# A change to a kernel

A Trainium2 kernel in raw Bass. Each change is traced through the code before it is run; then its result is given, and at the end why.

## The inputs

From the reference program:

~~~python
kernel_name = 'mk_gnn_preln_d4_gnn_r8_7ad552'
~~~

The reference program's inputs, by name, type and shape:

~~~text
x: float32 [12500, 48]
src: int32 [212500]
dst: int32 [212500]
edge_attr_40: float32 [212500, 40]
edge_weight: float32 [212500]
edge_weight1: float32 [212500, 1]
node_type_119: int32 [12500]
node_vec: float32 [12500]
L1_gnn_W1: float32 [48, 40]
L1_gnn_b1: float32 [48]
L1_gnn_W2: float32 [48, 48]
L1_gnn_b2: float32 [48]
L1_gnn_emb: float32 [119, 32]
L1_gnn_adaptW: float32 [32, 32]
L1_gnn_gamma: float32 [48]
L1_gnn_beta: float32 [48]
~~~

## The kernel

This version passes the check below. Parts that the changes do not touch are left out, as marked.

~~~python
import concourse.bass as bass
from concourse import mybir
from contextlib import ExitStack
N = 12500
C = 48
E = 212500
R = 40
NEL = 119
GE = 32
P = 128
NB_BITS = 7
NB = -(-N // P)
NPAD = NB * P
NBW = NB + 2
G = 4
RING = 4
GB = 2 * RING
U = G * GB
NG = -(-E // (P * U)) * GB
T = NG * G
TURNS = NG // GB
GS = 4
QS = NG // GS
# ... lines 24 to 31 stand in the diff
CT = C + 2
K = 4
TRASH = NPAD
NR = NPAD + P
CLEARS = 24
CLEARED = NR // CLEARS
CLEARED_P = 66
CUTOFF = 6.0
LN_EPS = 1e-5
BIG = 2.0 ** 100
LAYERS = 2
ZB = 7
ZR = 3
PI = 3.141592653589793
def gnn_kernel(nc, x, dst_cols, src_cols, dst_rows, src_rows, w_cols, logit_cols, logit_rows,
               attr_t, type_row, mult, w1_t, b1, w2e, emb, emb_t, adapt_t, gamma, beta, out):
    f32 = mybir.dt.float32
    i32 = mybir.dt.int32
    u16 = mybir.dt.uint16
# ... lines 51 to 54 left out
    ds = bass.ds
    with ExitStack() as ctx:
        def sb(name, shape, dt=f32):
            return ctx.enter_context(nc.sbuf_tensor(name, shape, dt))
        def sem(name):
            return ctx.enter_context(nc.semaphore(name))
# ... lines 61 to 63 left out
        table2 = dram("table2", (NPAD, CS))
        table3 = [dram(f"table3_{k}", (NPAD, C)) for k in range(LAYERS)]
        sums = [dram(f"sums{k}", (NR, CS)) for k in range(K)]
        rows16_dram = dram("rows16_dram", (2, NG, GW), u16)
        hid_dram = dram("hid_dram", (C, NG * GW))
# ... lines 69 to 71 left out
        acc = sb("acc", [P, NBW, CS])
        table = sb("table", [P, NBW, PARTS, CT], bf16)
        embq = table[:, :, :, :].rearrange("p b k c -> p (b k c)")[:, 0:NBW * PARTS * GE].rearrange("p (b k c) -> p b k c", k=PARTS, c=GE)
        scratch = sb("scratch", [P, NB * CS + 16])
        iota = sb("iota", [P, NBW * P], u16)
        dstf = sb("dstf", [P, TI])
        w = sb("w", [P, TI])
        cw = sb("cw", [P, T])
        lg = sb("lg", [P, TI])
        adapt = sb("adapt", [P, G + T])
        srow = sb("srow", [P, TI])
# ... lines 83 to 94 left out
        idx = sb("idx", [P, DEPTH * G], i32)
        rows = sb("rows", [P, RING * G, C0])
        onehot = sb("onehot", [P, G, P], bf16)
        onet = sb("onet", [P, GW], bf16)
        same = sb("same", [P, 2, G, P], bf16)
        drow = sb("drow", [P, 2, GW], u16)
        srcrow = sb("srcrow", [P, 2, GW], u16)
        lrow = sb("lrow", [P, 2, GW])
        attr = [srcrow[0:R, :, :].rearrange("p r e -> p (r e)").bitcast(f32), same[0:R, :, :, :].rearrange("p r u e -> p (r u e)").bitcast(f32)]
        hid = sb("hid", [C + 1, 2, GW])
        gate = sb("gate", [P, 2, G, CS])
        prod = sb("prod", [P, 2, G, CS])
        rest = sb("rest", [P, G, CS])
        parts = sb("parts", [P, 2, G, PARTS, CS], bf16)
# ... lines 109 to 114 left out
        dots = sb("dots", [P, G, GE])
        adaptg = sb("adaptg", [P, G])
        pen = scratch[:, 0:GW]
        junk = scratch[:, GW:2 * GW]
        def ps(name, shape):
            return ctx.enter_context(nc.psum_tensor(name, shape, f32))
        psum_acc = ctx.enter_context(nc.psum_tensor("psum_acc", [P, 2, 512], f32))
        psum_exp = [ps(f"psum_exp{r}", [P, 512]) for r in range(2)]
        psum_mlp = [ps(f"psum_mlp{r}", [P, 512]) for r in range(2)]
        psum_comb = [ps(f"psum_comb{r}", [P, 512]) for r in range(2)]
        zc = scratch[0:NEL, 0:ZR * ZB * P].bitcast(i32).rearrange("p (r n) -> p r n", r=ZR)
        zhot = scratch[0:NEL, ZR * ZB * P:(ZR + 2) * ZB * P].rearrange("p (r n) -> p r n", r=2)
        typec = sb("typec", [P, 1])
        ea = sb("ea", [NEL, 2 * GE])
        embts = sb("embts", [GE, NEL])
        adapts = sb("adapts", [GE, GE])
        stat = sb("stat", [P, 4, NB])
        tbl_flat = table[:, :, :, :].rearrange("p b k c -> p (b k c)").bitcast(f32)
        acc_flat = acc[:, :, :].rearrange("p b c -> p (b c)")
# ... lines 134 to 139 stand in the diff
        embst = tbl_flat[:, -NB * GE:].rearrange("p (b c) -> p b c", c=GE)
        embq32 = acc_flat[:, 0:NB * GE].rearrange("p (b c) -> p b c", c=GE)
        clear = scratch[0:CLEARED_P, -(CLEARED // CLEARED_P * CS):]
        dr_i = h_flat[0:QS, 0:GS * GW].bitcast(i32)
        sr_i = h_flat[0:QS, GS * GW:2 * GS * GW].bitcast(i32)
        rows16 = scratch[0:QS, GS * GW:2 * GS * GW].bitcast(u16).rearrange("q (k e) -> q k e", k=2)
        wk_i = stat[:, :, :].rearrange("p a b -> p (a b)").bitcast(i32)
        def by_partition(t, c):
            return t.rearrange("(p b) c -> p b c", p=P)[:, :, c[0]:c[1]]
        def layernorm_relu(link, nv, s_var, s_std, turn, src, dst, mul=None, room=None, made=None):
            squares = scratch[:, 0:NB * C].rearrange("p (b c) -> p b c", c=C) if room is None else room
            step = NB if room is None else NB // 2
            s, v, r = stat[:, 0, :], stat[:, 1, :], stat[:, 2, :]
            bc = lambda a: a.unsqueeze(2).to_broadcast([P, NB, C])
            link(nv.tensor_reduce(out=s, in_=src, axis=X_AXIS, op=ALU.add))
            link(nv.tensor_scalar(s, s, 1.0 / C, None, ALU.mult))
            link(nv.tensor_tensor(dst, src, bc(s), ALU.subtract))
            for b in range(0, NB, step):
                link(nv.tensor_tensor(squares, dst[:, b:b + step, :], dst[:, b:b + step, :], ALU.mult))
                link(nv.tensor_reduce(out=v[:, b:b + step], in_=squares, axis=X_AXIS, op=ALU.add))
            nv.tensor_scalar(v, v, 1.0 / C, LN_EPS, ALU.mult, ALU.add).then_inc(s_var, 1)
            nv.wait_ge(s_std, turn + 1)
            link(nv.reciprocal(r, stat[:, 3, :]))
            if mul is None:
                for b in range(0, NB, NB // 2):
                    half = dst[:, b:b + NB // 2, :]
                    last = nv.scalar_tensor_tensor(out=half, in0=half, scalar=0.0,
                                                   in1=r[:, b:b + NB // 2].unsqueeze(2).to_broadcast([P, NB // 2, C]),
                                                   op0=ALU.max, op1=ALU.mult)
                    if made is None:
                        link(last)
                    else:
                        last.then_inc(made, 1)
            else:
                link(nv.tensor_tensor(dst, dst, bc(r), ALU.mult))
                link(nv.tensor_tensor(dst, dst, mul.unsqueeze(1).to_broadcast([P, NB, C]), ALU.mult))
        halves = [slice(0, NB // 2), slice(NB // 2, NB)]
        def spread(a, b):
            return a[:, b].unsqueeze(2).to_broadcast([P, NB // 2, C])
# ... lines 179 to 184 left out
        def variance(link, nv, s_squared, s_var, turn, squares):
            v = stat[:, 1, :]
            for r, b in enumerate(halves):
                nv.wait_ge(s_squared, 2 * turn + r + 1)
                link(nv.tensor_reduce(out=v[:, b], in_=squares[:, b, :], axis=X_AXIS, op=ALU.add))
            nv.tensor_scalar(v, v, 1.0 / C, LN_EPS, ALU.mult, ALU.add).then_inc(s_var, 1)
        def square(act, s_centred, s_squared, turn, dst, squares):
            for r, b in enumerate(halves):
                act.wait_ge(s_centred, 2 * turn + r + 1)
# ... lines 194 to 199 left out
        def std(act, s_var, s_std, turn):
            act.wait_ge(s_var, turn + 1)
# ... lines 202 to 209 left out
        def table_out(sp, s_made, s_landed, dram_table, src):
            half = src.shape[1] // 2
            for k in range(2):
                sp.wait_ge(s_made, k + 1)
                sp.dma_start(dram_table.rearrange("(p b) c -> p (b c)", p=P)[:, k * half:(k + 1) * half],
                             src[:, k * half:(k + 1) * half]).then_inc(s_landed, 16)
            sp.wait_ge(s_landed, 32)
        nv = nc.vector
# ... lines 218 to 228 left out
        with nc.Block() as block:
            @block.sync
            def _(sp):
# ... lines 232 to 235 left out
                sp.dma_start(w[:, 0:T], w_cols).then_inc(s_w, 16)
                sp.dma_start(nodes[:, :, :].rearrange("p b c -> p (b c)"), x).then_inc(s_x, 16)
                sp.dma_start(lg[:, 0:T], logit_cols).then_inc(s_lg, 16)
# ... lines 239 to 242 left out
                sp.dma_start(ranges_dram, idx[0:QS, 0:2 * GS]).then_inc(s_rangeout, 16)
                sp.wait_ge(s_rangeout, 16)
                sp.dma_start(ranges[0:1, :], ranges_dram.rearrange("q j -> (q j)").unsqueeze(0)).then_inc(s_rangein, 16)
# ... lines 246 to 268 left out
            def _(dve):
# ... lines 270 to 272 left out
                for columns in (srow, dstf, w, lg):
                    nv.memset(columns[:, T:TI], 0.0)
# ... lines 275 to 278 left out
                nv.tensor_copy(dstf[:, 0:T], int_b)
                link(nv.tensor_scalar(int_c, int_a, NB_BITS, None, ALU.logical_shift_right))
                link(nv.tensor_scalar(int_a, int_a, P - 1, None, ALU.bitwise_and))
                link(nv.scalar_tensor_tensor(out=srow[:, 0:T], in0=int_a, scalar=float(NB), in1=int_c, op0=ALU.mult, op1=ALU.add))
                dve.wait_ge(s_rowints, 32)
                tmp = scratch[0:QS, 0:GS * GW].bitcast(i32)
# ... lines 285 to 296 left out
                pairs = idx[0:QS, 0:2 * GS].rearrange("q (j k) -> q j k", k=2)
# ... lines 298 to 300 left out
        with nc.Block() as block:
# ... lines 302 to 324 left out
            def _(dve):
# ... lines 326 to 333 left out
                room = tbl_flat[:, 0:NB // 2 * C].rearrange("p (b c) -> p b c", c=C)
# ... lines 335 to 337 left out
                link(nv.tensor_scalar(a, w[:, 0:T], -1.0, None, ALU.mult))
                link(nv.tensor_tensor(a, a, w[:, 0:T], ALU.max))
# ... lines 340 to 349 left out
                link(nv.scalar_tensor_tensor(out=c, in0=w[:, 0:T], scalar=CUTOFF, in1=c, op0=ALU.is_lt, op1=ALU.mult))
# ... lines 351 to 355 left out
            def _(pe):
                nc.tensor.matmul(psum_mlp[0][0:NEL, 0:GE], embts[:, :], adapts[:, :], start=True, stop=True).then_inc(s_eamm, 1)
                pe.wait_ge(s_ea, 1)
                for q in range(ZT):
# ... lines 360 to 362 left out
                    for b in range(ZB):
                        last = nc.tensor.matmul(psum_exp[q % 2][:, b * 2 * GE:(b + 1) * 2 * GE],
                                                zhot[:, q % 2, b * P:(b + 1) * P], ea[:, :], start=True, stop=True)
                    last.then_inc(s_zmm, 1)
            @block.scalar
            def _(act):
                for q in range(min(ZR, ZT)):
                    act.dma_start(zc[:, q, :], type_row[0, q * ZB * P:(q + 1) * ZB * P].partition_broadcast(NEL)).then_inc(s_zin[q], 16)
                for q in range(ZT):
# ... lines 372 to 375 left out
                    pv = psum_exp[q % 2][:, 0:ZB * 2 * GE].rearrange("p (b c) -> p b c", c=2 * GE)
                    nc.scalar.copy(embst[:, q * ZB:(q + 1) * ZB, :], pv[:, :, 0:GE])
                    nc.scalar.copy(embq32[:, q * ZB:(q + 1) * ZB, :], pv[:, :, GE:2 * GE]).then_inc(s_zout, 1)
                    if q == 5:
                        std(act, s_var, s_std, 0)
                    if q + ZR < ZT:
                        act.dma_start(zc[:, q % ZR, :], type_row[0, (q + ZR) * ZB * P:(q + ZR + 1) * ZB * P].partition_broadcast(NEL)).then_inc(s_zin[q % ZR], 16)
        s_rows = [sem(f"s_rows{j}") for j in range(RING)]
        s_prod32 = sem("s_prod32")
        s_part0 = sem("s_part0")
        s_rest = sem("s_rest")
        s_part1 = sem("s_part1")
        s_part2 = sem("s_part2")
        s_hot = sem("s_hot")
        s_mm = sem("s_mm")
        s_added = sem("s_added")
        s_onet = sem("s_onet")
        s_exp = sem("s_exp")
        s_pen = sem("s_pen")
        s_wmax = sem("s_wmax")
        s_maxed = sem("s_maxed")
# ... lines 397 to 402 stand in the diff
        wn_dve = nc.vector.alloc_register("dve_window")
        wn_act = nc.scalar.alloc_register("act_window")
        wn_pe = nc.tensor.alloc_register("pe_window")
        before_dve = nc.vector.alloc_register("dve_block_before")
        room_dve = nc.vector.alloc_register("dve_room")
        range_regs = {e: [e.alloc_register(f"range{k}_{n}") for k in range(2 * GB)]
                      for n, e in (("dve", nc.vector), ("pe", nc.tensor), ("act", nc.scalar))}
        def load_ranges(eng, i):
            regs = range_regs[eng]
            eng.load(regs, ranges[0:1, ds(i * (2 * GB), 2 * GB)])
            return [(eng.snap(regs[2 * j], min_val=0, max_val=NB - 1), eng.snap(regs[2 * j + 1], min_val=1, max_val=NB))
                    for j in range(GB)]
        def first_pass(name, src_table, cols, weights):
            s_idx = sem(name + "_idx")
            s_free = sem(name + "_free")
            s_clear = sem(name + "_clear")
            s_zero = sem(name + "_zero")
            s_cleared = sem(name + "_cleared")
            s_bcast = [sem(f"{name}_bcast{r}") for r in range(2)]
# ... lines 422 to 425 left out
            width = src_table.shape[1]
            with nc.Block() as block:
                @block.gpsimd
                def _(pool):
                    def gather(g, j):
                        pool.wait_ge(s_idx, g + 1)
                        pool.sem_inc(s_seen, 1)
                        for u in range(j % RING * G, (j % RING + 1) * G):
                            pool.indirect_dma_start(
                                out=rows[:, u, 0:width], out_offset=None, in_=src_table,
                                in_offset=bass.IndirectOffsetOnAxis(ap=idx[:, u:u + 1], axis=0)).then_inc(s_rows[j % RING], 16)
                    with pool.Fori(0, TURNS) as i:
# ... lines 438 to 441 left out
                def _(sp):
# ... lines 443 to 445 left out
                    def store_hidden(g, par):
                        sp.wait_ge(s_hid, g + 3)
                        sp.sem_inc(s_seen, 1)
                        sp.dma_start(hid_dram[:, ds(g * GW, GW)], hid[0:C, par, :]).then_inc(s_hidout[par], 16)
                    def load_pair(i, peeled):
                        for j in range(2):
                            sp.wait_ge(s_mlp1, i * 2 + (j + 1))
                            sp.sem_inc(s_seen, 1)
                            sp.dma_start(attr[j % 2], attr_t[:, ds((i * 2 + j) * GW, GW)]).then_inc(s_attr[j % 2], 16)
                            sp.wait_ge(s_free, i * 2 + (j + RING - 1))
                            sp.sem_inc(s_seen, 1)
                            sp.dma_start(drow[:, j % 2, :], rows16_dram[0, ds(i * 2 + j, 1), :].squeeze(0).partition_broadcast(P)).then_inc(s_bcast[j % 2], 16)
                            sp.dma_start(lrow[:, j % 2, :], logit_rows[ds(i * 2 + j, 1), :].squeeze(0).partition_broadcast(P)).then_inc(s_bcast[j % 2], 16)
# ... lines 459 to 461 left out
                    for c in range(K):
                        with sp.Fori(1 + c * CLEARS, 1 + (c + 1) * CLEARS) as i:
                            load_pair(i, False)
                            sp.dma_start(sums[c][ds((i - (1 + c * CLEARS)) * CLEARED, CLEARED), :].rearrange("(p r) c -> p (r c)", p=CLEARED_P),
# ... lines 466 to 474 left out
                def _(act):
                    def stage(slot, column):
                        nc.scalar.copy(idx[:, slot * G:(slot + 1) * G], srow[:, ds(column, G)]).then_inc(s_idx, 1)
                    def part0(g, par):
                        act.wait_ge(s_prod32, g + 1)
                        act.sem_inc(s_seen, 1)
                        nc.scalar.copy(parts[:, par, :, 0, 0:cols], prod[:, par, :, 0:cols]).then_inc(s_part0, 1)
                    def part1(g, par):
                        act.wait_ge(s_rest, g + 1)
                        act.sem_inc(s_seen, 1)
                        nc.scalar.copy(parts[:, par, :, 1, 0:cols], rest[:, :, 0:cols]).then_inc(s_part1, 1)
                    def weigh(i, j):
                        act.wait_ge(s_rows[j % RING], i * (GB // RING * 16 * G) + (j // RING + 1) * 16 * G)
                        act.sem_inc(s_seen, 1)
                        for u in range(G):
                            last = nc.scalar.activation(prod[:, j % 2, u, 0:cols], rows[:, j % RING * G + u, 0:cols], ACT.Copy,
                                                        scale=weights[:, ds(i * U + (j * G + u), 1)])
                        last.then_inc(s_prod32, 1)
                    for j in range(AHEAD):
                        stage(j, j * G)
# ... lines 495 to 500 left out
                    with act.Fori(0, TURNS) as i:
                        spans = load_ranges(act, i)
                        for j in range(GB):
                            act.wait_ge(s_bcast[j % 2], i * (16 * GB) + 32 * (j // 2 + 1))
                            act.sem_inc(s_seen, 1)
                            with act.Fori(*spans[j]) as k:
                                win = act.snap(wn_act)
                                act.wait_ge(s_maxed, win)
                                act.sem_inc(s_seen, 1)
                                nc.scalar.activation(pen[:, :], drow[:, j % 2, :], ACT.Abs, scale=BIG, bias=far[:, ds(k, 1)]).then_inc(s_pen, 1)
# ... lines 511 to 513 left out
                            nc.scalar.copy(adapt[:, ds(i * U + j * G, G)], adaptg[:, :])
                            stage((j + AHEAD) % RING, i * U + (j + AHEAD) * G)
# ... lines 516 to 525 left out
                    nc.scalar.copy(adapt[:, T:T + G], adaptg[:, :])
                @block.vector
                def _(dve):
                    nv.memset(clear, 0.0).then_inc(s_zero, 1)
                    nv.memset(acc_flat, 0.0).then_inc(s_clear, 1)
                    dve.wait_ge(s_clear, 1)
# ... lines 532 to 536 left out
                    def leave(g, par):
                        dve.wait_ge(s_part0, g + 1)
                        nv.tensor_tensor(rest[:, :, 0:cols], prod[:, par, :, 0:cols], parts[:, par, :, 0, 0:cols], ALU.subtract).then_inc(s_rest, 1)
                    def part2(g, par):
                        dve.wait_ge(s_part1, g + 1)
                        nv.tensor_tensor(parts[:, par, :, 2, 0:cols], rest[:, :, 0:cols], parts[:, par, :, 1, 0:cols], ALU.subtract).then_inc(s_part2, 1)
                    leave(0, 0)
                    with dve.Fori(0, TURNS) as i:
                        spans = load_ranges(dve, i)
                        for j in range(GB):
# ... lines 547 to 550 left out
                            with dve.Fori(*spans[j]) as k:
                                win = dve.snap(wn_dve)
                                nv.tensor_tensor(onehot[:, :, :], iota[:, ds(k * P, P)].unsqueeze(1).to_broadcast([P, G, P]),
                                                 dstf[:, ds(i * U + j * G, G)].unsqueeze(2).to_broadcast([P, G, P]),
                                                 ALU.is_equal).then_inc(s_hot, 1)
                                dve.wait_ge(s_exp, win)
                                dve.sem_inc(s_seen, 1)
                                nv.tensor_scalar(onet[:, :], drow[:, j % 2, :], node[:, ds(k, 1)], None, ALU.is_equal).then_inc(s_onet, 1)
                                dve.wait_ge(s_pen, win)
                                dve.wait_ge(s_maxed, win)
                                dve.sem_inc(s_seen, 1)
                                nv.tensor_tensor_reduce(out=junk, in0=lrow[:, j % 2, :], in1=pen[:, :], scale=1.0, scalar=-BIG,
                                                        op0=ALU.subtract, op1=ALU.max, accum_out=wmax[:, :]).then_inc(s_wmax, 1)
                                dve.wait_ge(s_added, win)
                                dve.wait_ge(s_mm, win)
                                nv.tensor_tensor(acc[:, ds(k, 1), 0:cols].rearrange("p b c -> p (b c)"), acc[:, ds(k, 1), 0:cols].rearrange("p b c -> p (b c)"),
                                                 psum_acc[:, 0, 0:cols], ALU.add).then_inc(s_added, 1)
                                dve.wait_ge(s_wmax, win)
                                nv.tensor_tensor(segmax[:, ds(k, 1)], segmax[:, ds(k, 1)], wmax[:, :],
# ... lines 570 to 572 left out
                            pq = psum_exp[j % 2][:, 0:G * GE].rearrange("p (g c) -> p g c", c=GE)
                            dve.wait_ge(s_closed, g + 1)
                            for u in range(G):
                                last = nv.tensor_tensor_reduce(out=dots[:, u, :], in0=rows[:, j % RING * G + u, C:C0], in1=pq[:, u, :], scale=1.0,
                                                               scalar=0.0, op0=ALU.mult, op1=ALU.add,
                                                               accum_out=adaptg[:, u:u + 1])
                            last.then_inc(s_free, 1)
                @block.tensor
                def _(pe):
                    pe.sem_inc(s_mlp1, 2)
                    pe.reg_mov(wn_pe, 1)
                    with pe.Fori(0, TURNS) as i:
                        spans = load_ranges(pe, i)
                        for j in range(GB):
# ... lines 587 to 593 left out
                            nc.tensor.matmul(psum_exp[j % 2][:, 0:G * GE], zeros[0:1, 0:P], zeros[0:1, 0:G * GE],
                                             start=True, stop=False)
                            pe.wait_ge(s_part2, g + 1)
                            pe.sem_inc(s_seen, 1)
                            with pe.Fori(*spans[j]) as k:
                                win = pe.snap(wn_pe)
                                pe.wait_ge(s_hot, win)
                                for u in range(G):
                                    for q in range(PARTS):
                                        last = nc.tensor.matmul(psum_acc[:, 0, 0:cols], onehot[:, u, :], parts[:, j % 2, u, q, 0:cols],
                                                                start=(u == 0 and q == 0), stop=(u == G - 1 and q == PARTS - 1))
                                last.then_inc(s_mm, 1)
                                pe.wait_ge(s_onet, win)
                                for u in range(G):
                                    for q in range(PARTS):
                                        last = nc.tensor.matmul(psum_exp[j % 2][:, u * GE:(u + 1) * GE], onet[:, u * P:(u + 1) * P],
                                                                embq[:, ds(k, 1), q, :].rearrange("p b c -> p (b c)"),
                                                                start=False, stop=False)
                                last.then_inc(s_exp, 1)
# ... lines 613 to 661 stand in the diff
                    dve.reg_mov(before_dve, NB)
                    def keep(win, s_made):
                        k = dve.snap(before_dve, min_val=0, max_val=NB)
                        block_acc = total[:, ds(k, 1), 0:cols].rearrange("p b c -> p (b c)")
                        dve.wait_ge(s_kept, win)
                        dve.wait_ge(s_picked, win + 1)
                        nv.tensor_tensor(block_acc, block_acc,
# ... lines 669 to 689 stand in the diff
                    if order == 0:
                        pe.sem_inc(s_picked, 2)
# ... lines 692 to 704 stand in the diff
                                                            hot[:, j % 2, u, :], ring[:, j * G + u, 0:cols],
                                                            start=(u == 0), stop=(u == G - 1))
                                last.then_inc(s_picked, 1)
                                pe.reg_add(wn_pe, wn_pe, 1)
        first_pass("l0", table0, C, w)
        s_var1 = sem("s_var1"); s_std1 = sem("s_std1"); s_centred1 = sem("s_centred1"); s_squared1 = sem("s_squared1")
        s_hm = sem("s_hm"); s_high = sem("s_high"); s_left = sem("s_left"); s_middle = sem("s_middle")
        hm = scratch[:, 0:NB * C].rearrange("p (b c) -> p b c", c=C)
        left1 = acc[:, 0:NB, 0:C]
        with nc.Block() as block:
            @block.vector
            def _(dve):
                link = chain(dve, "s_epi0_chain")
                for b in halves:
                    link(nv.tensor_tensor(nodes[:, b, :], nodes[:, b, :], acc[:, b, 0:C], ALU.add))
                centre(link, nv, s_centred1, nodes[:, :, :], h[:, :, :])
                variance(link, nv, s_squared1, s_var1, 0, hm)
                link(nv.memset(table[:, NB:NBW, :, :], 0.0))
                link(nv.tensor_tensor(adapt[:, G:], adapt[:, G:], cw[:, :], ALU.mult))
# ... lines 724 to 732 left out
                small = stat[:, 0, :].unsqueeze(2)
                split(link, table[:, 0:NB, :, C:C + 1], multc[:, :].unsqueeze(2), small)
                split(link, table[:, 0:NB, :, C + 1:CT], segmax[:, 0:NB].unsqueeze(2), small)
# ... lines 736 to 739 left out
            def _(act):
                square(act, s_centred1, s_squared1, 0, h[:, :, :], hm)
                std(act, s_var1, s_std1, 0)
                for r, b in enumerate(halves):
                    act.wait_ge(s_hm, r + 1)
                    nc.scalar.copy(table[:, b, 0, 0:C], hm[:, b, :]).then_inc(s_high, 1)
                for r, b in enumerate(halves):
                    act.wait_ge(s_left, r + 1)
                    nc.scalar.copy(table[:, b, 1, 0:C], left1[:, b, :]).then_inc(s_middle, 1)
# ... lines 749 to 764 left out
        with nc.Block() as block:
            @block.sync
            def _(sp):
                with sp.Fori(0, TURNS) as i:
                    for j in range(GB):
# ... lines 770 to 772 left out
                        sp.dma_start(hid[0:C, j % 2, :], hid_dram[:, ds(g * GW, GW)]).then_inc(s_hidin[j % 2], 16)
                        sp.wait_ge(s_msg, g + 1)
                        sp.sem_inc(s_seen, 1)
                        sp.dma_start(drow[:, j % 2, :], rows16_dram[0, ds(g, 1), :].squeeze(0).partition_broadcast(P)).then_inc(s_in[j % 2], 16)
                        sp.dma_start(srcrow[:, j % 2, :], rows16_dram[1, ds(g, 1), :].squeeze(0).partition_broadcast(P)).then_inc(s_in[j % 2], 16)
# ... lines 778 to 780 left out
            def _(dve):
# ... lines 782 to 790 left out
                def turn(i, peeled):
                    spans = load_ranges(dve, i)
                    for j in range(GB):
# ... lines 794 to 797 left out
                        with dve.Fori(*spans[j]) as k:
                            win = dve.snap(wn1_dve)
                            dve.wait_ge(s_exp1, win)
                            dve.sem_inc(s_seen, 1)
                            nv.tensor_scalar(onet[:, :], drow[:, j % 2, :], node[:, ds(k, 1)], None, ALU.is_equal).then_inc(s_onet1, 1)
# ... lines 803 to 806 left out
                        for u in range(G):
                            nv.tensor_scalar(same[:, j % 2, u, :], srcrow[:, j % 2, u * P:(u + 1) * P],
                                             srow[:, ds(i * U + (j * G + u), 1)], None, ALU.is_equal).then_inc(s_same, 1)
# ... lines 810 to 813 left out
                        for u in range(G):
                            nv.tensor_tensor_reduce(out=onehot[:, u, 0:P], in0=same[:, j % 2, u, :], in1=lower[:, :], scale=1.0, scalar=0.0,
# ... lines 816 to 819 left out
                        nv.scalar_tensor_tensor(out=dmp[:, :], in0=srow[:, ds(i * U + j * G, G)], scalar=trash[:, 0:1],
# ... lines 821 to 823 left out
                        ph = psum_exp[j % 2][:, 0:G * CT].rearrange("p (g c) -> p g c", c=CT)
                        nv.tensor_tensor(lg[:, ds(i * U + j * G, G)], lg[:, ds(i * U + j * G, G)], ph[:, :, C + 1], ALU.subtract)
                        dve.wait_ge(s_gate, g + 3)
                        nv.tensor_tensor(prod[:, j % 2, :, :], gate[:, j % 2, :, :], ph[:, :, 0:CS], ALU.mult).then_inc(s_msg, 1)
                        dve.wait_ge(s_dmp, g + 1)
                        dve.wait_ge(s_landed, g + (RING - 1))
                        nv.tensor_tensor(idx[:, j % RING * G:(j % RING + 1) * G], srow[:, ds(i * U + j * G, G)], dmp[:, :],
                                         ALU.subtract).then_inc(s_idx1, 1)
                turn(0, True)
                with dve.Fori(1, TURNS) as i:
                    turn(i, False)
# ... lines 835 to 837 left out
            def _(pe):
                pe.sem_inc(s_mlp, 2)
                pe.reg_mov(wn1_pe, 1)
                def second_layer(i, j):
# ... lines 842 to 845 left out
                    for u in range(G):
                        last = nc.tensor.matmul(psum_mlp[j % 2][:, u * C:(u + 1) * C], hid[:, j % 2, u * P:(u + 1) * P], w2s[:, :],
                                                start=True, stop=True)
                    last.then_inc(s_mlp, 1)
                def combine(g, par):
# ... lines 851 to 853 left out
                    for u in range(G):
                        for q in range(PARTS):
                            last = nc.tensor.matmul(psum_comb[par][:, u * CS:(u + 1) * CS], same[:, par, u, :], parts[:, par, u, q, :],
                                                    start=(q == 0), stop=(q == PARTS - 1))
                    last.then_inc(s_comb, 1)
                def turn(i, peeled):
                    spans = load_ranges(pe, i)
                    for j in range(GB):
                        g = i * GB + j
                        pe.wait_ge(s_msg, g + 1)
                        nc.tensor.matmul(psum_exp[j % 2][:, 0:G * CT], zeros[0:1, 0:P], zeros[0:1, 0:G * CT], start=True, stop=False)
                        with pe.Fori(*spans[j]) as k:
                            win = pe.snap(wn1_pe)
                            pe.wait_ge(s_onet1, win)
                            for u in range(G):
                                for q in range(PARTS):
                                    last = nc.tensor.matmul(psum_exp[j % 2][:, u * CT:(u + 1) * CT], onet[:, u * P:(u + 1) * P],
                                                            table[:, ds(k, 1), q, :].rearrange("p b c -> p (b c)"),
                                                            start=False, stop=False)
                            last.then_inc(s_exp1, 1)
                            pe.reg_add(wn1_pe, wn1_pe, 1)
                        nc.tensor.matmul(psum_exp[j % 2][:, 0:G * CT], zeros[0:1, 0:P], zeros[0:1, 0:G * CT], start=False,
# ... lines 876 to 880 left out
                turn(0, True)
                with pe.Fori(1, TURNS) as i:
                    turn(i, False)
                combine(NG - 1, (NG - 1) % 2)
            @block.scalar
            def _(act):
                act.sem_inc(s_out, 2)
                act.sem_inc(s_gate, 2)
                def part0(g, par):
                    act.wait_ge(s_msg, g + 3)
                    act.sem_inc(s_seen, 1)
                    nc.scalar.copy(parts[:, par, :, 0, :], prod[:, par, :, :]).then_inc(s_p0, 1)
                def part1(g, par):
                    act.wait_ge(s_r, g + 1)
                    act.sem_inc(s_seen, 1)
                    nc.scalar.copy(parts[:, par, :, 1, :], rest[:, :, :]).then_inc(s_p1, 1)
                def hand_over(g, slot):
# ... lines 898 to 900 left out
                    nc.scalar.activation(rows[:, slot * G:(slot + 1) * G, 0:CS],
                                         psum_comb[slot % 2][:, 0:G * CS].rearrange("p (g c) -> p g c", c=CS), ACT.Copy).then_inc(s_out, 1)
                def turn(i, peeled):
                    for j in range(GB):
# ... lines 905 to 909 left out
                        for u in range(G):
                            t = i * U + (j * G + u)
                            last = nc.scalar.activation(gate[:, j % 2, u, 0:C], psum_mlp[j % 2][:, u * C:(u + 1) * C], ACT.Identity,
                                                        scale=cw[:, ds(t, 1)], bias=adapt[:, ds(t + G, 1)])
                        last.then_inc(s_gate, 1)
# ... lines 915 to 919 left out
                turn(0, True)
                with act.Fori(1, TURNS) as i:
                    turn(i, False)
# ... lines 923 to 925 left out
            def _(pool):
                pool.sem_inc(s_landed, RING)
                def turn(i, peeled):
                    for j in range(GB):
# ... lines 930 to 934 left out
                        for u in range(j * G, (j + 1) * G):
                            c, slot = u % K, u % (RING * G)
                            if u >= K or not peeled:
                                pool.wait_ge(s_scat[c], i * (16 * U // K) + 16 * (u // K))
                                pool.sem_inc(s_seen, 1)
                            pool.indirect_dma_start(out=sums[c], out_offset=bass.IndirectOffsetOnAxis(ap=idx[:, slot:slot + 1], axis=0),
                                                    in_=rows[:, slot, 0:CS], in_offset=None, compute_op=ALU.add).then_inc(s_scat[c], 16)
                        pool.sem_inc(s_landed, 1)
                turn(0, True)
                with pool.Fori(1, TURNS) as i:
                    turn(i, False)
                for c in range(K):
                    pool.wait_ge(s_scat[c], 16 * T // K)
# ... lines 948 to 951 left out
        n49 = NB * CS
        half49 = n49 // 2
        flat_acc = acc_flat[:, 0:n49]
        def copy_room(c, r):
            if c == 3:
                return tbl_flat[:, n49:n49 + half49] if r == 0 else tbl_flat[:, 0:half49]
            return (acc_flat, tbl_flat, scratch)[c][:, r * half49:(r + 1) * half49]
        t2 = tbl_flat[:, 0:n49].rearrange("p (b c) -> p b c", c=CS)
        sq2 = scratch[:, 0:NB * C].rearrange("p (b c) -> p b c", c=C)
        agg = acc[:, 0:NB, 0:C]
        with nc.Block() as block:
            @block.sync
            def _(sp):
# ... lines 965 to 969 left out
                table_out(sp, s_t2, s_t2out, table2, tbl_flat[:, 0:n49])
            @block.vector
            def _(dve):
# ... lines 973 to 975 left out
                link(nv.tensor_tensor(nodes[:, :, :], nodes[:, :, :], betab[:, :].unsqueeze(1).to_broadcast([P, NB, C]), ALU.add))
                for r, b in enumerate(halves):
# ... lines 978 to 984 left out
                    link(nv.tensor_scalar(tot, acc[:, b, C], 1e-8, None, ALU.max))
# ... lines 986 to 990 left out
                link(nv.memset(t2[:, :, C:CS], 1.0))
                dve.wait_ge(s_std2, 1)
                link(nv.reciprocal(stat[:, 2, :], stat[:, 3, :]))
                for b in halves:
                    link(nv.tensor_tensor(agg[:, b, :], agg[:, b, :], spread(stat[:, 2, :], b), ALU.mult))
                    link(nv.tensor_tensor(agg[:, b, :], agg[:, b, :], gammab[:, :].unsqueeze(1).to_broadcast([P, NB // 2, C]), ALU.mult))
                    link(nv.tensor_tensor(nodes[:, b, :], nodes[:, b, :], agg[:, b, :], ALU.add))
                centre(link, nv, s_centred2, nodes[:, :, :], t2[:, :, 0:C])
                variance(link, nv, s_squared2, s_var2, 1, sq2)
                dve.wait_ge(s_std2, 2)
                link(nv.reciprocal(stat[:, 2, :], stat[:, 3, :]))
                for b in halves:
                    nv.scalar_tensor_tensor(out=t2[:, b, 0:C], in0=t2[:, b, 0:C], scalar=0.0, in1=spread(stat[:, 2, :], b),
                                            op0=ALU.max, op1=ALU.mult).then_inc(s_t2, 1)
            @block.scalar
            def _(act):
                nc.scalar.activation(lg[:, :], lg[:, :], ACT.Exp).then_inc(s_exped, 1)
                square(act, s_centred2, s_squared2, 0, agg, sq2)
                std(act, s_var2, s_std2, 0)
# ... lines 1010 to 1016 stand in the diff
        with nc.Block() as block:
            @block.sync
            def _(sp):
                table_out(sp, s_h3, s_h3out, table3[0], h_flat)
            @block.vector
            def _(dve):
                link = chain(dve, "s_epi2_chain")
                a3 = acc[:, 0:NB, 0:C]
                link(nv.tensor_scalar(stat[:, 0, :], acc[:, 0:NB, C], 1e-30, None, ALU.max))
                link(nv.reciprocal(stat[:, 1, :], stat[:, 0, :]))
                for b in halves:
                    link(nv.tensor_tensor(a3[:, b, :], a3[:, b, :], spread(stat[:, 1, :], b), ALU.mult))
                    nv.tensor_scalar(e3[:, b, :], a3[:, b, :], 0.0, None, ALU.min).then_inc(s_neg, 1)
                for b in halves:
                    link(nv.scalar_tensor_tensor(out=nodes[:, b, :], in0=a3[:, b, :], scalar=0.0, in1=nodes[:, b, :], op0=ALU.max, op1=ALU.add))
                for r, b in enumerate(halves):
                    dve.wait_ge(s_elu, r + 1)
                    link(nv.scalar_tensor_tensor(out=nodes[:, b, :], in0=e3[:, b, :], scalar=-1.0, in1=nodes[:, b, :], op0=ALU.add, op1=ALU.add))
                centre(link, nv, s_centred3, nodes[:, :, :], h[:, :, :])
                variance(link, nv, s_squared3, s_var3, 0, e3)
                dve.wait_ge(s_std3, 1)
                link(nv.reciprocal(stat[:, 2, :], stat[:, 3, :]))
                for b in halves:
                    nv.scalar_tensor_tensor(out=h[:, b, :], in0=h[:, b, :], scalar=0.0, in1=spread(stat[:, 2, :], b),
                                            op0=ALU.max, op1=ALU.mult).then_inc(s_h3, 1)
            @block.scalar
            def _(act):
                for r, b in enumerate(halves):
                    act.wait_ge(s_neg, r + 1)
                    nc.scalar.activation(e3[:, b, :], e3[:, b, :], ACT.Exp).then_inc(s_elu, 1)
                square(act, s_centred3, s_squared3, 0, h[:, :, :], e3)
# ... lines 1048 to 1054 stand in the diff
            def _(sp):
                sp.dma_start(table3[1].rearrange("(p b) c -> p (b c)", p=P), acc_flat[:, 0:NB * C]).then_inc(s_y1out, 16)
                sp.wait_ge(s_y1out, 16)
        def average(dve):
# ... lines 1059 to 1065 stand in the diff
            def _(dve):
                for b in halves:
                    nv.scalar_tensor_tensor(out=nodes[:, b, :], in0=y1[:, b, :], scalar=third, in1=nodes[:, b, :],
                                            op0=ALU.mult, op1=ALU.add).then_inc(s_res, 1)
            @block.sync
            def _(sp):
                for r in range(2):
                    sp.wait_ge(s_res, r + 1)
                    sp.dma_start(out[:, r * NB // 2 * C:(r + 1) * NB // 2 * C], nodes[:, halves[r], :].rearrange("p b c -> p (b c)")).then_inc(s_resout, 16)
                sp.wait_ge(s_resout, 32)
def kernel(x, src, dst, edge_attr_40, edge_weight, edge_weight1, node_type_119, node_vec, L1_gnn_W1, L1_gnn_b1,
           L1_gnn_W2, L1_gnn_b2, L1_gnn_emb, L1_gnn_adaptW, L1_gnn_gamma, L1_gnn_beta):
    import numpy as np
    import concourse.bacc as bacc
    from concourse.bass_utils import run_bass_kernel_spmd
    def padded(a, n, fill=0):
        a = np.asarray(a)
        return np.concatenate([a, np.full((n - a.shape[0],) + a.shape[1:], fill, a.dtype)])
    def node_major(a):
# ... lines 1085 to 1087 left out
    ne = T * P
    last = NPAD - 1
    s, d = padded(src, ne, last), padded(dst, ne, last)
    ew, lgt = padded(edge_weight, ne), padded(np.asarray(edge_weight1)[:, 0], ne)
    arrays = {
        "x": node_major(x),
        "dst_cols": d.reshape(T, P).T, "src_cols": s.reshape(T, P).T,
        "dst_rows": d.reshape(NG, GW), "src_rows": s.reshape(NG, GW),
        "w_cols": ew.reshape(T, P).T, "logit_cols": lgt.reshape(T, P).T, "logit_rows": lgt.reshape(NG, GW),
        "attr_t": padded(edge_attr_40, ne).T,
        "type_row": padded(node_type_119, NPAD).reshape(1, NPAD),
        "mult": node_major(node_vec),
        "w1_t": np.asarray(L1_gnn_W1).T, "b1": np.asarray(L1_gnn_b1).reshape(C, 1),
        "w2e": np.concatenate([np.asarray(L1_gnn_W2).T, np.asarray(L1_gnn_b2).reshape(1, C)]),
        "emb": np.asarray(L1_gnn_emb), "emb_t": np.asarray(L1_gnn_emb).T, "adapt_t": np.asarray(L1_gnn_adaptW).T,
# ... lines 1103 to 1112 left out
~~~

## The check

Each version is built for the chip and then run in the instruction-level simulator with its race detector on. The run must end, and the outputs must be finite and agree with the reference within bounds. A version can fail by a data race, a semaphore race, a deadlock, NaN or inf, wrong values, a read of memory that it has not written, or a refusal by the build. The simulator fills memory that was never written with NaN and refuses most reads of bytes that still belong to an earlier tile.

## Change 1, to the kernel above

~~~diff
--- before.py
+++ after.py
@@ -24,8 +24,8 @@
 GW = G * P
 AHEAD = 3
 DEPTH = GB
-LEAD = DEPTH - 2
-TI = T + LEAD * G
+HALF = GB // 2
+TI = T + U
 PARTS = 3
 C0 = C + GE
 CS = C + 1
@@ -134,6 +134,8 @@
         h_flat = h[:, :, :].rearrange("p b c -> p (b c)")
         ring = tbl_flat[:, 0:DEPTH * G * CS].rearrange("p (s c) -> p s c", c=CS)
         hot = tbl_flat[:, DEPTH * G * CS:DEPTH * G * CS + 2 * GW].rearrange("p (r u e) -> p r u e", r=2, u=G)
+        weight = tbl_flat[:, DEPTH * G * CS + 2 * GW:DEPTH * G * CS + 2 * GW + U]
+        target = [psum_exp[r][:, 0:U] for r in range(2)]
         int_a = tbl_flat[:, 0:T].bitcast(i32)
         int_b = tbl_flat[:, T:2 * T].bitcast(i32)
         int_c = tbl_flat[:, 2 * T:3 * T].bitcast(i32)
@@ -397,6 +399,11 @@
         s_closed = sem("s_closed")
         s_seen = sem("s_seen")
         s_landed_rows = [sem(f"s_landed_rows{j}") for j in range(DEPTH)]
+        s_staged = [sem(f"s_staged{r}") for r in range(2)]
+        s_over = [sem(f"s_over{r}") for r in range(2)]
+        s_weighed = [sem(f"s_weighed{j}") for j in range(DEPTH)]
+        s_reset = sem("s_reset")
+        s_flushed = sem("s_flushed")
         s_spread = sem("s_spread")
         s_picked = sem("s_picked")
         s_kept = sem("s_kept")
@@ -613,49 +620,53 @@
                                 pe.reg_add(wn_pe, wn_pe, 1)
                             nc.tensor.matmul(psum_exp[j % 2][:, 0:G * GE], zeros[0:1, 0:P], zeros[0:1, 0:G * GE],
                                              start=False, stop=True).then_inc(s_closed, 1)
-        def light_pass(order, name, src_table, cols, weights, total, before=None):
-            s_idx = sem(name + "_idx")
-            s_done = sem(name + "_done")
-            s_clear = sem(name + "_clear")
-            s_weighed = sem(name + "_weighed")
-            s_flushed = sem(name + "_flushed")
-            arrived = order * TURNS * 16 * G
+        def light_pass(order, src_table, cols, weights, total, before=None):
+            turns_before = order * TURNS
             with nc.Block() as block:
                 @block.gpsimd
                 def _(pool):
                     with pool.Fori(0, TURNS) as i:
+                        turn = pool.snap(i + (turns_before + 1))
                         for j in range(GB):
-                            pool.wait_ge(s_idx, i * GB + (j + 1))
-                            pool.sem_inc(s_seen, 1)
+                            if j % HALF == 0:
+                                pool.wait_ge(s_staged[j // HALF], turn)
+                                pool.sem_inc(s_seen, 1)
                             for u in range(j * G, (j + 1) * G):
                                 pool.indirect_dma_start(
                                     out=ring[:, u, 0:cols], out_offset=None, in_=src_table,
                                     in_offset=bass.IndirectOffsetOnAxis(ap=idx[:, u:u + 1], axis=0)).then_inc(s_landed_rows[j], 16)
                 @block.scalar
                 def _(act):
-                    def stage(slot, column):
-                        nc.scalar.copy(idx[:, slot * G:(slot + 1) * G], srow[:, ds(column, G)]).then_inc(s_idx, 1)
-                    for j in range(LEAD):
-                        stage(j, j * G)
+                    def stage(half, turn):
+                        slots = slice(half * HALF * G, (half + 1) * HALF * G)
+                        column = turn * U + half * HALF * G
+                        nc.scalar.copy(target[half][:, slots], dstf[:, ds(column, HALF * G)])
+                        nc.scalar.copy(weight[:, slots], weights[:, ds(column, HALF * G)])
+                        nc.scalar.copy(idx[:, slots], srow[:, ds(column, HALF * G)]).then_inc(s_staged[half], 1)
+                    stage(0, 0)
                     with act.Fori(0, TURNS) as i:
+                        turn = act.snap(i + (turns_before + 1))
+                        arrived = act.snap(i * (16 * G) + (turns_before + 1) * (16 * G))
                         for j in range(GB):
-                            act.wait_ge(s_done, i * GB + (j + 1))
-                            act.sem_inc(s_seen, 1)
-                            stage((j + LEAD) % DEPTH, i * U + (j + LEAD) * G)
-                            act.wait_ge(s_landed_rows[j], i * (16 * G) + (arrived + 16 * G))
-                            act.sem_inc(s_seen, 1)
-                            for u in range(G):
-                                last = nc.scalar.activation(ring[:, j * G + u, 0:cols], ring[:, j * G + u, 0:cols], ACT.Copy,
-                                                            scale=weights[:, ds(i * U + (j * G + u), 1)])
-                            last.then_inc(s_weighed, 1)
+                            act.wait_ge(s_landed_rows[j], arrived)
+                            for u in range(j * G, (j + 1) * G):
+                                last = nc.scalar.activation(ring[:, u, 0:cols], ring[:, u, 0:cols], ACT.Copy, scale=weight[:, u:u + 1])
+                            last.then_inc(s_weighed[j], 1)
+                            if j == 1:
+                                act.wait_ge(s_over[1], turn)
+                                act.sem_inc(s_seen, 1)
+                                stage(1, i)
+                            if j == HALF + 1:
+                                act.wait_ge(s_over[0], turn)
+                                act.sem_inc(s_seen, 1)
+                                stage(0, i + 1)
                 @block.vector
                 def _(dve):
                     if before is not None:
                         before(dve)
-                    nv.memset(acc_flat, 0.0).then_inc(s_clear, 1)
-                    nv.memset(psum_acc[:, :, 0:CS], 0.0).then_inc(s_clear, 1)
-                    dve.wait_ge(s_clear, 2)
-                    dve.sem_inc(s_done, 1)
+                    nv.memset(acc_flat, 0.0).then_inc(s_reset, 1)
+                    nv.memset(psum_acc[:, :, 0:CS], 0.0).then_inc(s_reset, 1)
+                    dve.wait_ge(s_reset, 2 * (order + 1))
                     if order == 0:
                         dve.sem_inc(s_kept, 1)
                         dve.reg_mov(wn_dve, 1)
@@ -669,21 +680,27 @@
                                          psum_acc[:, ds((win + 1) & 1, 1), 0:cols].rearrange("p r c -> p (r c)"), ALU.add).then_inc(s_made, 1)
                     with dve.Fori(0, TURNS) as i:
                         spans = load_ranges(dve, i)
+                        turn = dve.snap(i + (turns_before + 1))
                         for j in range(GB):
+                            if j % HALF == 0:
+                                dve.wait_ge(s_staged[j // HALF], turn)
+                                dve.sem_inc(s_seen, 1)
                             dve.reg_mov(room_dve, dve.snap(wn_dve))
                             with dve.Fori(*spans[j]) as k:
                                 win = dve.snap(wn_dve)
                                 dve.wait_ge(s_picked, dve.snap(room_dve))
-                                dve.sem_inc(s_seen, 1)
                                 nv.tensor_tensor(hot[:, j % 2, :, :],
                                                  iota[:, ds(k * P, P)].unsqueeze(1).to_broadcast([P, G, P]),
-                                                 dstf[:, ds(i * U + j * G, G)].unsqueeze(2).to_broadcast([P, G, P]),
+                                                 target[j // HALF][:, j * G:(j + 1) * G].unsqueeze(2).to_broadcast([P, G, P]),
                                                  ALU.is_equal).then_inc(s_spread, 1)
                                 keep(win, s_kept)
                                 dve.reg_mov(before_dve, k)
                                 dve.reg_add(wn_dve, wn_dve, 1)
                                 dve.reg_add(room_dve, wn_dve, 1)
-                            dve.sem_inc(s_done, 1)
+                            if j == 0:
+                                dve.sem_inc(s_over[1], 1)
+                            if j == HALF:
+                                dve.sem_inc(s_over[0], 1)
                     keep(dve.snap(wn_dve), s_flushed)
                 @block.tensor
                 def _(pe):
@@ -692,13 +709,12 @@
                         pe.reg_mov(wn_pe, 1)
                     with pe.Fori(0, TURNS) as i:
                         spans = load_ranges(pe, i)
+                        turn = pe.snap(i + (turns_before + 1))
                         for j in range(GB):
-                            pe.wait_ge(s_weighed, i * GB + (j + 1))
+                            pe.wait_ge(s_weighed[j], turn)
                             pe.sem_inc(s_seen, 1)
                             with pe.Fori(*spans[j]) as k:
                                 win = pe.snap(wn_pe)
-                                pe.wait_ge(s_kept, win)
-                                pe.sem_inc(s_seen, 1)
                                 pe.wait_ge(s_spread, win)
                                 for u in range(G):
                                     last = nc.tensor.matmul(psum_acc[:, ds(win & 1, 1), 0:cols].rearrange("p r c -> p (r c)"),
@@ -1010,7 +1026,7 @@
                 square(act, s_centred2, s_squared2, 1, t2[:, :, 0:C], sq2)
                 std(act, s_var2, s_std2, 1)
                 act.wait_ge(s_exped, 1)
-        light_pass(0, "l2", table2, CS, lg, acc)
+        light_pass(0, table2, CS, lg, acc)
         s_var3 = sem("s_var3"); s_std3 = sem("s_std3"); s_centred3 = sem("s_centred3"); s_squared3 = sem("s_squared3")
         s_neg = sem("s_neg"); s_elu = sem("s_elu"); s_h3 = sem("s_h3"); s_h3out = sem("s_h3out")
         e3 = scratch[:, 0:NB * C].rearrange("p (b c) -> p b c", c=C)
@@ -1048,7 +1064,7 @@
                 std(act, s_var3, s_std3, 0)
         third = 1.0 / (LAYERS + 1)
         y1 = acc_flat[:, 0:NBW * C].rearrange("p (b c) -> p b c", c=C)
-        light_pass(1, "l3a", table3[0], C, w, y1)
+        light_pass(1, table3[0], C, w, y1)
         s_y1out = sem("s_y1out")
         with nc.Block() as block:
             @block.sync
@@ -1059,7 +1075,7 @@
             link = chain(dve, "s_epi3_chain")
             link(nv.tensor_tensor(h[:, :, :], h[:, :, :], y1[:, 0:NB, :], ALU.add))
             link(nv.scalar_tensor_tensor(out=nodes[:, :, :], in0=h[:, :, :], scalar=third, in1=nodes[:, :, :], op0=ALU.mult, op1=ALU.add))
-        light_pass(2, "l3b", table3[1], C, w, y1, average)
+        light_pass(2, table3[1], C, w, y1, average)
         s_res = sem("s_res"); s_resout = sem("s_resout")
         with nc.Block() as block:
             @block.vector
~~~

### Trace

1. Hunks in order.
- Constants: `LEAD` goes, `HALF = GB // 2` = 4, and `TI = T + U`. With NG = 416 and T = 1664, TURNS = 52 and TI goes from 1688 to 1696.
- Views: `weight` is 32 columns of `tbl_flat`; `target[r]` is columns 0:32 of `psum_exp[r]`.
- Semaphores: `s_staged`, `s_over`, `s_weighed[j]`, `s_reset` and `s_flushed` are now made once, shared by the three light passes.
- `light_pass` gpsimd: waits `s_staged[j // HALF]` twice a turn.
- scalar: `stage` copies 16 columns into `target`, `weight` and `idx`; `s_over` gates it.
- vector: `s_reset` counts by pass, `target` replaces `dstf`, `s_over` is incremented after j = 0 and j = 4, and a `s_seen` increment goes.
- tensor: waits `s_weighed[j]`; `pe.wait_ge(s_kept, win)` is removed.
- Three call sites lose the name argument.

2. Space and shapes. `weight` starts at 8*4*49 + 2*512 = 2592 and ends at 2624. `tbl_flat` holds 100*3*50/2 = 7500 floats, so it fits, above `ring` (to 1568) and `hot` (to 2592). The four TI buffers grow by 8 floats each, 128 bytes per partition together. The last `stage(0, i + 1)` at i = 51 reads columns 1664:1680, inside 1696; `nv.memset(columns[:, T:TI], 0.0)` covers them for `srow`, `dstf`, `w` and `lg`.

3. Operands. ACT writes fp32 into PSUM and DVE reads one PSUM input in the `is_equal`; both are legal. `weight[:, u:u + 1]` is a per-partition fp32 scale in SBUF. No gpsimd or DMA access touches PSUM. No refusal appears here.

4. Is `weight` visible to the ACT instruction that reads it? Half 1 is written at j = 1 and read at j = 4 behind `act.wait_ge(s_landed_rows[j], arrived)`. In pass 0 that gather waited on `s_staged[1]`, carried by the last of the three copies. ACT is a strict FIFO, so the chain reaches the weight copy. Closed for pass 0.

5. May `stage(1, i)` overwrite `target[1]` while DVE reads it? The last reader is the hot of j = 7 in turn i-1. DVE increments `s_over[1]` after j = 0 of turn i, where `keep` has run `dve.wait_ge(s_picked, win + 1)`. `s_picked` starts at 2, so this means matmul win-1 is complete, and it had waited on `s_spread` for that hot. The same wait frees `ring` half 1 for new gathers. The old half 1 gathers landed before ACT's waits in turn i-1 passed. Half 0 has the same argument with j = 4 and j = 3. Every span has a first value of at least 0 and an end of at least 1; that each holds a window is suggested by the ranges, whose building lines are partly left out.

6. Does removing the `s_kept` wait expose `psum_acc`? Matmul win writes bank win & 1. `keep(win-1)` reads bank win & 1, and on DVE it precedes hot(win), whose `s_spread` the PE awaits. The Trainium skill gives VectorE a strict FIFO queue, and this hot also sits behind `keep(win-1)` in the datapath. For win = 1 the memset precedes hot(1). No failure is established here.

7. Pass 0 progress. Pool turn 0 needs `s_staged[0]` >= 1, given by `stage(0, 0)`. ACT weighs j = 0 and 1, then waits `s_over[1]` >= 1; DVE j = 0 needs `s_picked` from groups already weighed. ACT at j = 5 waits `s_over[0]` >= 1, which DVE gives after j = 4, with `s_weighed[4]` already up. In a middle turn, i = 20, the wait is 21: `s_staged[0]` reached it through `stage(0, 20)` in turn 19. No cycle.

8. Counts over a whole pass.
- `s_over[0]` and `s_over[1]`: 52 each, matching `turns_before` = 52.
- `s_weighed[j]`: 52. `s_landed_rows[j]`: 52*64, matching `arrived`.
- `s_reset`: 2 per pass, matching `2 * (order + 1)`.
- `s_staged[1]`: one per turn, 52.
- `s_staged[0]`: `stage(0, 0)` before the loop plus `stage(0, i + 1)` for every i from 0 to 51, hence 53.

Is the 53rd accounted for? `turn = pool.snap(i + (turns_before + 1))` with `turns_before = order * TURNS` adds only 52 a pass. The printed body of `light_pass` has no clear of `s_staged`.

9. Pass 1, turn 0. The wait is `s_staged[0]` >= 53, already true from pass 0. Pool issues its indirect DMAs at once, reading `idx[:, 0:1]` onward, while ACT in the same block runs `nc.scalar.copy(idx[:, slots], ...)` for `stage(0, 0)`. No other wait stands between them. Values would also be wrong: the leftover `idx[:, 0:16]` holds the padded columns, node row 0. DVE passes its own `s_staged[0]` >= 53 likewise and may read `target[0]` as ACT writes that bank.

10. Turn 1 of pass 1 needs 54, met by `stage(0, 0)`, not by `stage(0, 1)`. Thus the half 0 gathers of turn 1 no longer follow `s_over[0]`, and may refill `ring` under matmuls still reading it. In pass 2 the count is ahead by two. The increments all come from ACT in order, so the fault is a wait met too early rather than competing increments.

11. The removed `s_seen` increments after some waits carry no data; what else rests on them is not visible.

12. Forecast: pass 0 should run clean. At the opening of the second light pass, the unordered gather read of `idx` against ACT's copy, with `target[0]` beside it, should be reported as a data race on every schedule. Wrong values would only be seen if the race went unreported.

Verdict before the run: it fails with a data race (chance of passing: 4 in 100).

### Result

The version failed with a data race.

~~~text
RaceCondition: Single-core race (core 0)
READ(idx) without proper synchronization with prior op WRITE(idx) which is Activation instruction #9233, but this READ is only synchronized with Activation instructions through #9230.
Prior Instruction I-7678 : ACT TensorCopy out=[dt.int32@idx_set:[[32, 128], [1, 16]]] in=[dt.float32@srow_set:[[1696, 128], [1, 16]]]  update:S[s_staged0]++1
Current Instruction I-7576 :  PL DMACopy out=[dt.float32@table_set:[[7500, 128], [1, 48]]] in=[dt.float32@table3_0_set:[[48, 12544], [1, 48]], dt.int32@idx_set:[[32, 128], [1, 1]], R[Pool_last_index_7574]] queue=qPoolDynamic mode=Copy oob_is_err=True cce_op=AluOpType.bypass single_packet=False ant_dge_precooked=False  update:S[s_landed_rows0]+=16
~~~

## Trying a fix

Steps 8 and 9 found it: `I-7576` gathers from `table3_0`, so it is in the second light pass; `I-7678` is `stage(0, 0)`'s 16-column `idx` copy, Activation #9233. Sync reaches only #9230, since `s_staged[0]` was already 53. Both printed `s_staged` waits need one extra count per earlier pass for half 0.

~~~diff
--- before.py
+++ after.py
@@ -630,5 +630,5 @@
                         for j in range(GB):
                             if j % HALF == 0:
-                                pool.wait_ge(s_staged[j // HALF], turn)
+                                pool.wait_ge(s_staged[j // HALF], turn + (order if j == 0 else 0))
                                 pool.sem_inc(s_seen, 1)
                             for u in range(j * G, (j + 1) * G):
@@ -684,5 +684,5 @@
                         for j in range(GB):
                             if j % HALF == 0:
-                                dve.wait_ge(s_staged[j // HALF], turn)
+                                dve.wait_ge(s_staged[j // HALF], turn + (order if j == 0 else 0))
                                 dve.sem_inc(s_seen, 1)
                             dve.reg_mov(room_dve, dve.snap(wn_dve))
~~~

Half 0 now waits for 54 at the opening of pass 1 and 107 at that of pass 2, exactly what `stage(0, 0)` brings after 53 or 106; later turns stay in step. Half 1, `s_over` and `s_weighed` keep 52 a pass. No buffer, semaphore or increment is added. The remaining risk is a fault in pass 1 or 2 hidden by this early stop, since only pass 0 is shown to get through. Chance of passing: 88 in 100.

The patched version passed the check.

The run confirms that with the extra count on half 0 all three light passes end race-free with matching values in the simulator; the patched version was not run on a chip. It cures the fault: no semaphore or increment is added, and the shared semaphores and half-turn staging stay. The message does not itself name `stage(0, 0)`; that reading rests on step 9. The two patched waits were tested only together.

## Why change 1 failed

The rule is that a wait whose count the increments of an earlier pass have already reached does not order what follows it after the work of the new pass; that this happens here comes from the arithmetic of the code. Before the change `s_idx` was made anew in each `light_pass`, so stages left over at the end of one pass could not meet a wait of the next. A chip would be harmed too: the Trainium skill's overview says that engines are ordered only by semaphores, so Pool could gather by leftover indices (not run).

The trace in hindsight. The trace's forecast was right, by the real cause; step 8 decided it with its count, and step 9 carried that to the pair which the message names. Recounted: T = 1664, `weight` ending at 2624, the turn-20 wait of 21, and pass 1's 54 met by `stage(0, 0)`. The early `ring` refill of step 10 and the `target[0]` read of step 9 were not reported. Both come from the same count, and the patched version has neither. Its unchanged lines support steps 5 and 6 in the simulator, including the dropped `s_kept` wait. Step 5 left the range-building lines open, and step 11 the use of `s_seen`.

To carry over. When per-pass semaphores become shared across passes, count each one's increments over a whole pass, prologue and last prefetch included, and compare with the offset that the next pass's waits add; a surplus can make its first wait already true, and leaves the later ones met too early by the same amount.
